# A change to a kernel

A Trainium2 kernel in raw Bass. Each change is traced through the code before it is run; then its result is given, and at the end why.

## The inputs

From the reference program:

~~~python
kernel_name = 'mk_seq_postln_d1_jaxref_r4_88f30e'
~~~

The reference program's inputs, by name, type and shape:

~~~text
L0_attn_x: float32 [16, 512, 256]
L0_attn_qkv_w: float32 [768, 256]
L0_attn_proj_w: float32 [256, 256]
L0_attn_proj_b: float32 [256]
L0_attn_slopes: float32 [16]
L0_ffn_routing_W: float32 [8, 256]
L0_ffn_expert_bias: float32 [8]
L0_ffn_sW1: float32 [256, 128]
L0_ffn_sb1: float32 [128]
L0_ffn_sW2: float32 [128, 256]
L0_ffn_sb2: float32 [256]
L0_ffn_rW1: float32 [8, 256, 128]
L0_ffn_rb1: float32 [8, 128]
L0_ffn_rW2: float32 [8, 128, 256]
L0_ffn_rb2: float32 [8, 256]
~~~

## The kernel

This version passes the check below. Parts that the changes do not touch are left out, as marked.

~~~python
from contextlib import ExitStack
import numpy as np
import concourse.bass as bass
from concourse import mybir
ALU = mybir.AluOpType
ACT = mybir.ActivationFunctionType
F32 = mybir.dt.float32
BF16 = mybir.dt.bfloat16
F16 = mybir.dt.float16
F32R = mybir.dt.float32r
AX = mybir.AxisListType.X
NB, T, C = 16, 512, 256
H, D = 16, 16
E = 8
# ... lines 15 to 44 stand in the diff
def bank_uses():
# ... lines 46 to 52 stand in the diff
def build(nc, A, out):
    with ExitStack() as ctx:
        _build(nc, ctx, A, out)
def _build(nc, ctx, A, out):
    def sb(name, shape, dt=F32):
        return ctx.enter_context(nc.sbuf_tensor(name, shape, dt))
    def ps(name, shape, dt=F32):
        return ctx.enter_context(nc.psum_tensor(name, shape, dt))
    def dr(name, shape, dt):
# ... lines 62 to 72 stand in the diff
    w2 = sb("w2", [128, 9, C])
    rw = sb("rw", [128, 2, 32])
    b1 = sb("b1", [128, 9])
    ebb = sb("ebb", [128, 4, E])
    sb2 = sb("sb2", [128, C])
    rb2 = sb("rb2", [E, C])
# ... lines 79 to 96 stand in the diff
    sc = sb("sc", [128, 2, 16])
    scr = sb("scr", [128, 2, 16])
    z = sb("z", [128, 4, C])
    x1 = [sb(f"x1_{i}", [128, 4, C]) for i in range(2)]
    x1T = [sb(f"x1T_{i}", [128, 2, T]) for i in range(2)]
# ... lines 102 to 110 left out
    th = sb("th", [128, T])
    cf = sb("cf", [128, 2, T])
    zb = sb("zb", [128, T])
    hs = [sb(f"hs{i}", [128, T]) for i in range(2)]
    pS = [ps(f"pS{i}", [128, T]) for i in range(2)]
    pT = [ps(f"pT{i}", [128, T]) for i in range(2)]
# ... lines 117 to 142 stand in the diff
    s_th, s_a, s_hs, s_z2, s_o = (sem(n) for n in ("s_th", "s_a", "s_hs", "s_z2", "s_o"))
    G = bank_uses()
    SETS = 5
    def R(i):
        return rr[:, i, :, :]
    def RB(i):
        return rm[:, i, :].rearrange("p (t a) -> p t a", a=1).broadcast_to([128, 4, E])
# ... lines 150 to 169 stand in the diff
                e.wait_ge(s_x1, b)
            e.dma_start(z[:, :, :], A["x"][b].rearrange("(t p) c -> p t c", p=128)).then_inc(l_x, 16)
        def parts_out(b, i):
            half_, side = divmod(i, 2)
            hs_ = slice(half_ * 8, half_ * 8 + 8)
# ... lines 175 to 203 stand in the diff
            e.dma_start(d_sum[g % 2][:, :], pvs[16:128:32, g % SETS, :]).then_inc(sum_w[g % 2], 16)
        def sums_in(g):
# ... lines 206 to 212 left out
        def rec_rows(g):
            e.wait_ge(rec_w[g % 2], 16 * (g // 2 + 1))
            if g > 1:
                e.wait_ge(s_att, g - 1)
# ... lines 217 to 219 left out
        def comb_out(b):
            e.wait_ge(g_free, full("comb", 0, b))
            e.dma_start(d_comb, cT[:, :]).then_inc(comb_w, 16)
# ... lines 223 to 229 stand in the diff
        load_xT(0)
        e.dma_start(rope[:, 0, :], A["k_cos"]).then_inc(l_rope, 16)
        e.dma_start(rope[:, 1, :], A["k_sin"]).then_inc(l_rope, 16)
        e.dma_start(idf[:, :], A["k_idf"]).then_inc(l_id, 16)
        load_x(0)
        e.dma_start(wp[:, :, :], A["wp"]).then_inc(l_w, 16)
        for t_, e_ in stage:
            e.dma_start(t_.rearrange("p (e c n) -> p e c n", c=2, n=128), A["w1"][:, e_]).then_inc(l_w, 16)
        e.dma_start(w2[:, :, :], A["w2"]).then_inc(l_w, 16)
        e.dma_start(rw[:, :, :], A["rwT"]).then_inc(l_w, 16)
        e.dma_start(b1[:, :], A["b1"]).then_inc(l_w, 16)
        e.dma_start(sb2[:, :], A["sb2"].rearrange("(a c) -> a c", a=1).broadcast_to([128, C])).then_inc(l_w, 16)
        for t in range(4):
            e.dma_start(ebb[:, t, :], A["eb"].rearrange("(a c) -> a c", a=1).broadcast_to([128, E])).then_inc(l_w, 16)
# ... lines 244 to 252 stand in the diff
            if s > 16 and s % 16 == 3 and s <= NT + 3:
                m_rows_in((s - 3) // 16 - 1)
# ... lines 255 to 261 left out
                if (b := due(s, EVAC + 8 + 16 * g)) >= 0:
                    rec_rows(4 * b + g)
# ... lines 264 to 273 stand in the diff
                    assemble(2 * b + i)
            if (b := due(s, XT_LOAD)) > 0:
                load_xT(b)
            if (b := due(s, NORM1 + 1 - 64)) > 0:
                load_x(b)
            if (b := due(s, NORM2 + 1)) >= 0:
                e.wait_ge(s_o, b + 1)
                e.dma_start(out[b].rearrange("(t p) c -> p t c", p=128), x1[b % 2][:, :, :]).then_inc(out_w, 16)
# ... lines 282 to 310 stand in the diff
            e.wait_ge(s_exp, 4 * w + 4)
            e.wait_ge(g_free, full("v", 1, b))
            if kt == 0 and g > 0:
                e.wait_ge(s_ev, g)
            for hh in range(4):
                h = (g % 4) * 4 + hh
                last = e.matmul(pV[32 * hh:32 * hh + 32, :], vv[b % 2][:, kt, h, :], ee[:, w % 3, hh, :],
                                start=(kt == 0), stop=(kt == 3))
            last.then_inc(s_pv, 1)
# ... lines 320 to 352 stand in the diff
            if b == 0:
                e.wait_ge(l_id, 16)
            for t in range(4):
                last = e.transpose(pG[:, t * 128:t * 128 + 128], x1[b % 2][:, t, c * 128:c * 128 + 128], idf[:, :])
            last.then_inc(g_full, 1)
        def route(b):
            bank("route", 0, b)
            e.wait_ge(g_free, full("turn", 1, b))
            for n in range(4):
                for t in range(4):
                    last = e.matmul(pG[32 * t:32 * t + 32, 0:128], rw[:, n // 2, :],
                                    x1T[n % 2][:, n // 2, t * 128:t * 128 + 128], start=(n == 0), stop=(n == 3))
            last.then_inc(g_full, 1)
        def logits(b):
            bank("logits", 0, b)
            e.transpose(pG[:, 0:128], lgT[:, :], idf[:, :]).then_inc(g_full, 1)
        def comb(b):
            bank("comb", 0, b)
            e.wait_ge(s_comb, b + 1)
# ... lines 372 to 425 stand in the diff
            if (b := due(s, ROUTE)) >= 0:
                route(b)
            if (b := due(s, ROUTE + 1)) >= 0:
                logits(b)
# ... lines 430 to 437 stand in the diff
        def link(ins):
            nonlocal links
            links += 1
            ins.then_inc(s_link, 1)
# ... lines 442 to 456 stand in the diff
            e.transpose(mT[:, i, :], mp[:, i, :, :, :].rearrange("p h a t -> p (h a t)")).then_inc(s_mT, 1)
        def reciprocals(g):
# ... lines 459 to 461 left out
            e.reciprocal(scr[:, g % 2, :], sc[:, g % 2, :]).then_inc(s_rec, 1)
        def scale_att(g):
            e.wait_ge(rec_in[g % 2], 64 * (g // 2 + 1))
            e.tensor_tensor(pvs[:, g % SETS, :], pvs[:, g % SETS, :], rb[:, g % 2, :], ALU.mult).then_inc(s_att, 1)
        def shuffle(b, i):
            e.wait_ge(g_free, full("qk", i, b))
            if 4 * b + i:
                e.wait_ge(s_part, 4 * b + i)
            e.stream_shuffle(sh[:, :], raw[:, :], SWAP).then_inc(s_sh, 1)
        def rotate(i):
            e.wait_ge(s_sh, i + 1)
            if i == 0:
                e.wait_ge(l_rope, 32)
            link(e.tensor_tensor(raw[:, :], raw[:, :], rope[:, 0, :], ALU.mult))
# ... lines 476 to 489 stand in the diff
            e.wait_ge(g_full, full("proj", j, b))
            e.tensor_tensor(zz, pG[:, :], zz, ALU.add).then_inc(g_free, 1)
            e.wait_ge(g_free, full("proj", j, b))
# ... lines 493 to 500 left out
        def norm1(b):
# ... lines 502 to 506 left out
            for t in range(4):
                last = e.tensor_scalar(x1[b % 2][:, t, :], z[:, t, :], mv[:, 0, t, 0:1], rs[:, 0, t:t + 1],
# ... lines 509 to 544 left out
        def top(b, n):
            src = (7, 11)[n]
# ... lines 547 to 559 left out
            linked()
            if n == 0:
                link(e.scalar_tensor_tensor(R(11), R(8), -1e30, R(7), ALU.mult, ALU.add))
# ... lines 563 to 583 stand in the diff
            e.wait_ge(s_x1b, b + 1)
            e.tensor_tensor(xx, pD[j][:, :, :].rearrange("p t c -> p (t c)"), xx, ALU.add).then_inc(s_z2, 1)
            e.wait_ge(s_z2, 2 * b + j + 1)
            for t in (2 * j, 2 * j + 1):
                link(e.bn_stats(st[:, 1, t, :], x1[b % 2][:, t, :]))
        def norm2(b):
            e.wait_ge(s_pow, pows(b, 1))
            for t in range(4):
# ... lines 592 to 639 stand in the diff
            for c in range(2):
                if (b := due(s, TURN[c] + 1)) >= 0:
# ... lines 642 to 644 left out
            for g in range(4):
                if (b := due(s, EVAC + 5 + 16 * g)) >= 0:
                    reciprocals(4 * b + g)
# ... lines 648 to 654 stand in the diff
            if (b := due(s, NORM1)) >= 0:
                norm1(b)
            for part in range(2):
                if (b := due(s, SOFTPLUS + part)) >= 0:
                    softplus(b, part)
            for n in range(2):
# ... lines 661 to 667 stand in the diff
            if (b := due(s, NORM2)) >= 0:
# ... lines 669 to 684 stand in the diff
            w, hh = u // 4, u % 4
            e.wait_ge(s_t, u + 1)
# ... lines 687 to 694 stand in the diff
                e.wait_ge(g_full, full("proj", 1, (g - SETS) // 4))
            e.copy(pvs[:, g % SETS, :], pV[:, :]).then_inc(s_ev, 1)
        def qk(b, i):
            e.wait_ge(g_full, full("qk", i, b))
            if 4 * b + i:
                e.wait_ge(s_part, 4 * b + i)
            e.copy(raw[:, :], pG[:, :]).then_inc(g_free, 1)
        def v(b, j):
            e.wait_ge(g_full, full("v", j, b))
            if b == 0:
                e.wait_ge(s_set, 1)
            if b > 1:
                e.wait_ge(s_pv, 16 * (b - 1))
            e.copy(vv[b % 2][:, 2 * j:2 * j + 2, :, 0:16],
                   pG[:, :].rearrange("p (k h d) -> p k h d", k=2, h=H)).then_inc(g_free, 1)
# ... lines 710 to 717 left out
        def comb(b):
# ... lines 719 to 721 left out
            e.copy(cT[:, :], pG[0:E, 0:T]).then_inc(g_free, 1)
        def up(b, x):
            n = 9 * b + x
            e.wait_ge(g_full, full("up", x, b))
            if n > 0:
                e.wait_ge(s_hs, n)
            if n == 0:
                e.wait_ge(s_w1, 1)
            e.activation(zb[:, :], pG[:, :], ACT.Identity, bias=b1[:, x:x + 1]).then_inc(g_free, 1)
            e.wait_ge(g_free, full("up", x, b))
# ... lines 732 to 744 stand in the diff
            for g in range(4):
# ... lines 746 to 755 stand in the diff
                    turn_high(b, c)
            if (b := due(s, ROUTE)) >= 0:
                route(b)
            if (b := due(s, ROUTE + 3)) >= 0:
                e.wait_ge(s_lg, b + 1)
                e.activation(R(3), R(2), ACT.Exp).then_inc(s_u, 1)
# ... lines 762 to 768 stand in the diff
        ropes = 0
        def rotate(n):
            nonlocal ropes
            def step(out_, a, b_, op):
                nonlocal ropes
                ropes += 1
                e.tensor_tensor(out_, a, b_, op).then_inc(s_rope, 1)
            e.wait_ge(s_sh, n + 1)
# ... lines 777 to 795 stand in the diff
                if b == 0:
                    e.wait_ge(l_w, 224)
                for t in range(4):
                    last = e.tensor_tensor(x1[b % 2][:, t, :], x1[b % 2][:, t, :], sb2[:, :], ALU.add)
                last.then_inc(s_x1b, 1)
            if (b := due(s, SOFTPLUS + 2)) >= 0:
# ... lines 802 to 811 stand in the diff
    f = np.float32
    t = {}
    inv = (f(1.0) / (f(10000.0) ** (np.arange(0, D, 2, dtype=f) / f(D)))).astype(f)
    fr = (np.arange(T, dtype=f)[:, None] * inv[None, :]).astype(f)
    row = np.arange(128) % D
# ... lines 817 to 833 stand in the diff
def kernel(**inputs):
# ... lines 835 to 839 left out
    wp = np.zeros((4, 4, 32, C), np.float32)
# ... lines 841 to 843 left out
    w1 = np.concatenate([i["L0_ffn_sW1"][None], i["L0_ffn_rW1"]])
# ... lines 845 to 864 left out
~~~

## The check

Each version is built for the chip and then run in the instruction-level simulator with its race detector on. The run must end, and the outputs must be finite and agree with the reference within bounds. A version can fail by a data race, a semaphore race, a deadlock, NaN or inf, wrong values, a read of memory that it has not written, or a refusal by the build. The simulator fills memory that was never written with NaN and refuses most reads of bytes that still belong to an earlier tile.

## Change 1, to the kernel above

~~~diff
--- before.py
+++ after.py
@@ -15,30 +15,29 @@
 NT = NB * 64
 LAG = 29
 PVLAG = 5
-ROWS = 116
 EPS = 1e-5
-QPART = (0, 0, 1, 1, 0, 2)
-KPART = (0, 1, 0, 1, 2, 0)
+NBOUND = 7
 SWAP = [(i // 16) * 16 + (i % 16 + 8) % 16 for i in range(32)]
-QK = (-62, -53, -44, -34)
-V = (-13, -11)
-ASSEMBLE = (-24, -2)
-XT_LOAD = -73
+QK = ((-58, -57), (-42, -41), (-26, -25), (-6, -5))
+V = ((-34, -33), (-15, -14))
+XT_LOAD = -68
+ASSEMBLE = (-31, 5)
 EVAC = 46
-PROJ = (105, 107)
-NORM1 = 110
-TURN = (112, 114)
-ROUTE = 116
-UP = (119, 134, 138, 143, 147, 152, 156, 161, 165)
-SOFTPLUS = 120
-TOP2 = 126
-COMB = 129
-NORM2 = 172
-FIRST, LAST = -73, NT + 112
-BANK = ([(("qk", i), QK[i]) for i in range(4)] + [(("v", j), V[j]) for j in range(2)]
-        + [(("proj", j), PROJ[j]) for j in range(2)] + [(("turn", c), TURN[c]) for c in range(2)]
+PROJ = ((107, 107, 108, 108), (109, 109, 111, 111))
+NORM1 = 113
+TURN = (115, 116)
+ROUTE = 117
+UP = ((120, 120), (137, 137), (141, 141), (145, 145), (149, 149), (153, 153), (157, 157), (161, 161), (165, 165))
+DOWN = 3
+SOFTPLUS = 121
+TOP2 = 128
+COMB = 131
+NORM2 = 174
+FIRST, LAST = -68, NT + 114
+BANK = ([(("qk", i), QK[i][0]) for i in range(4)] + [(("v", j), V[j][0]) for j in range(2)]
+        + [(("proj", j), PROJ[j][0]) for j in range(2)] + [(("turn", c), TURN[c]) for c in range(2)]
         + [(("route", 0), ROUTE), (("logits", 0), ROUTE + 1), (("comb", 0), COMB)]
-        + [(("up", e), UP[e]) for e in range(9)])
+        + [(("up", e), UP[e][0]) for e in range(9)])
 def due(s, at):
     b, r = divmod(s - at, 64)
     return b if r == 0 and 0 <= b < NB else -1
@@ -46,7 +45,7 @@
     order = [(job, due(s, at)) for s in range(FIRST, LAST) for job, at in BANK if due(s, at) >= 0]
     return {use: n for n, use in enumerate(order)}
 def pows(b, k):
-    order = [(b_, k_) for s in range(FIRST, LAST) for k_, at in ((0, PROJ[1] + 1), (1, UP[8] + 5)) if (b_ := due(s, at)) >= 0]
+    order = [(b_, k_) for s in range(FIRST, LAST) for k_, at in ((0, PROJ[1][-1] + 1), (1, NORM2 - 1)) if (b_ := due(s, at)) >= 0]
     return order.index((b, k)) + 1
 def downs(n):
     return 10 * (n // 9) + n % 9 + 1
@@ -62,11 +61,11 @@
         return nc.dram_tensor(name, shape, dt, kind="Internal").ap()
     def sem(name):
         return ctx.enter_context(nc.semaphore(name))
-    qa = [sb(f"qa{i}", [128, 8, T], BF16) for i in range(3)]
-    ka = [sb(f"ka{i}", [128, 8, T], BF16) for i in range(3)]
+    qa = [sb(f"qa{i}", [128, 4, T]) for i in range(3)]
+    ka = [sb(f"ka{i}", [128, 4, T]) for i in range(3)]
     ee = sb("ee", [128, 3, 4, T])
     vv = [sb(f"vv{i}", [128, 4, H, 32]) for i in range(2)]
-    xT = sb("xT", [128, 2, T])
+    xT = [sb(f"xT{i}", [128, 2, T]) for i in range(2)]
     wqkv = sb("wqkv", [128, 2, 768])
     wp = sb("wp", [128, 4, C])
     w1 = [sb(f"w1_{i}", [128, 9, 2, 128]) for i in range(2)]
@@ -79,18 +78,18 @@
     rope = sb("rope", [128, 2, T])
     raw = sb("raw", [128, T])
     sh = sb("sh", [128, T])
-    parts = sb("parts", [128, 3, T], BF16)
+    parts = sb("parts", [128, 2, T])
     idf = sb("idf", [128, 128])
-    tri = sb("tri", [128, 2, 128], BF16)
-    mA = sb("mA", [128, 2, H, 128], F16)
-    mB = sb("mB", [128, H, 128], F16)
+    tri = sb("tri", [128, 4, 128], BF16)
+    msk = sb("msk", [128, 2, 64], BF16)
+    mAB = sb("mAB", [128, 2, 8, 64], BF16)
     sl = sb("sl", [128, H])
-    slp = sb("slp", [128, 2, H])
-    slq = sb("slq", [128, 2, H], F16)
+    slb = sb("slb", [128, H], BF16)
+    slp = sb("slp", [128, 7, H])
     slc = sb("slc", [128, 1])
     negm = sb("negm", [128, 2, 4, 4])
-    mp = sb("mp", [128, 2, 4, 2, 4], BF16)
-    mT = sb("mT", [128, 2, 32], BF16)
+    mp = sb("mp", [128, 2, 4, 2, 4])
+    mT = sb("mT", [128, 2, 32])
     lgT = sb("lgT", [128, 128])
     pvs = sb("pvs", [128, 5, T])
     rb = sb("rb", [128, 2, T])
@@ -117,26 +116,26 @@
     pV = ps("pV", [128, T])
     pG = ps("pG", [128, T])
     pD = [ps(f"pD{i}", [128, 2, C]) for i in range(2)]
-    d_part = [dr(f"d_part{i}", [2, 3, H, D, T], BF16) for i in range(2)]
-    d_bias = dr("d_bias", [2, 3, 3, H, T], BF16)
-    d_m = dr("d_m", [2, 4, 4, 2, 4, 32], BF16)
+    d_part = [dr(f"d_part{i}", [2, 2, H, D, T], F32) for i in range(2)]
+    d_bias = [dr("d_qbias", [2 * NBOUND, H, T], F32), dr("d_kbias", [2 * NBOUND + 2, H, T], F32)]
+    d_m = dr("d_m", [2, 4, 4, 2, 4, 32], F32)
     d_sum = [dr(f"d_sum{i}", [4, T], F32) for i in range(2)]
     d_comb = dr("d_comb", [E, T], F32)
     d_rec = [dr(f"d_rec{i}", [4, T], F32) for i in range(2)]
-    hot, pos, pv_ = ee[:, 0, 1, 0:H], ee[:, 0, 0, 0:384], ee[:, 1, 0, 0:384]
-    pb = cf[:, :, :].rearrange("p a t -> p (a t)").bitcast(BF16)[:, 0:1536].rearrange("p (a t) -> p a t", a=3)
+    hot = ee[:, 1, 0, 0:H]
+    pos = ee[:, 0, :, :].rearrange("p a t -> p (a t)")[:, 0:30 * 64].rearrange("p (r e) -> p r e", e=64)
     stage = ((x1[0][:, :, :].rearrange("p t c -> p (t c)"), slice(0, 4)),
              (x1[1][:, :, :].rearrange("p t c -> p (t c)"), slice(4, 8)), (th[:, 0:C], slice(8, 9)))
-    l_qkv, l_xT, l_rope, l_sl, l_pos, l_ind, l_id, l_x, l_w = (
-        sem(n) for n in ("l_qkv", "l_xT", "l_rope", "l_sl", "l_pos", "l_ind", "l_id", "l_x", "l_w"))
+    l_qkv, l_xT, l_rope, l_sl, l_pos, l_id, l_x, l_w = (
+        sem(n) for n in ("l_qkv", "l_xT", "l_rope", "l_sl", "l_pos", "l_id", "l_x", "l_w"))
     b_w, comb_w, out_w, p_w = sem("b_w"), sem("comb_w"), sem("out_w"), sem("p_w")
     qk_in = [sem(f"qk_in{i}") for i in range(3)]
     m_w, m_in, sum_w, sum_in, rec_w, rec_in, cf_in = (
         [sem(f"{n}{i}") for i in range(2)] for n in ("m_w", "m_in", "sum_w", "sum_in", "rec_w", "rec_in", "cf_in"))
     s_s, s_max, s_t, s_exp, s_pv, s_ev = (sem(n) for n in ("s_s", "s_max", "s_t", "s_exp", "s_pv", "s_ev"))
     g_full, g_free, s_d = sem("g_full"), sem("g_free"), sem("s_d")
-    s_link, s_set, s_bias, s_mA, s_w1, s_rb2 = (
-        sem(n) for n in ("s_link", "s_set", "s_bias", "s_mA", "s_w1", "s_rb2"))
+    s_link, s_set, s_bias, s_slope, s_qscale, s_w1, s_w2 = (
+        sem(n) for n in ("s_link", "s_set", "s_bias", "s_slope", "s_qscale", "s_w1", "s_w2"))
     s_mT, s_sh, s_rec, s_att, s_rope, s_part = (sem(n) for n in ("s_mT", "s_sh", "s_rec", "s_att", "s_rope", "s_part"))
     s_ve, s_pow, s_x1, s_x1T, s_x1b = (sem(n) for n in ("s_ve", "s_pow", "s_x1", "s_x1T", "s_x1b"))
     s_lg, s_u, s_sp, s_act, s_comb = (sem(n) for n in ("s_lg", "s_u", "s_sp", "s_act", "s_comb"))
@@ -150,20 +149,21 @@
     def full(job, i, b):
         return G[(job, i), b] + 1
     def units_in(unit):
-        return 16 * 14 * (unit // 3 + 1)
+        return 16 * 16 * (unit // 3 + 1)
     block = ctx.enter_context(nc.Block())
     @block.sync
     def _(e):
         def bias_rows(u):
             hs_ = slice((u % 2) * 8, (u % 2) * 8 + 8)
-            e.dma_start(ka[u % 3][96:105, :, :],
-                        d_bias[0].rearrange("r p h t -> (r p) h t")[:, hs_, :]).then_inc(qk_in[u % 3], 16)
-            e.dma_start(qa[u % 3][105:114, :, :],
-                        d_bias[1].rearrange("r p h t -> (r p) h t")[:, hs_, :]).then_inc(qk_in[u % 3], 16)
+            for dst, src in ((qa[u % 3], d_bias[0]), (ka[u % 3], d_bias[1])):
+                for half_ in range(2):
+                    r0 = 64 * half_ + 48
+                    e.dma_start(dst[r0:r0 + (14 if src is d_bias[0] else 16), :, :],
+                                src[:, hs_].rearrange("r (a c) t -> c r a t", c=2)[half_]).then_inc(qk_in[u % 3], 16)
         def load_xT(b):
-            if b:
-                e.wait_ge(g_full, full("v", 1, b - 1))
-            e.dma_start(xT[:, :, :], A["xT"].rearrange("(c p) n -> p c n", p=128)[:, :, b * T:(b + 1) * T]
+            if b > 1:
+                e.wait_ge(g_full, full("qk", 3, b - 2))
+            e.dma_start(xT[b % 2][:, :, :], A["xT"].rearrange("(c p) n -> p c n", p=128)[:, :, b * T:(b + 1) * T]
                         ).then_inc(l_xT, 16)
         def load_x(b):
             if b:
@@ -175,29 +175,33 @@
             e.wait_ge(s_part, 4 * b + i + 1)
             if b > 1:
                 e.wait_ge(qk_in[(2 * (b - 2) + half_) % 3], units_in(2 * (b - 2) + half_))
-            for p in range(3):
-                e.dma_start(d_part[b % 2][side, p, hs_].rearrange("h d t -> (h d) t"), parts[:, p, :]).then_inc(p_w, 16)
+            e.dma_start(d_part[b % 2][side].rearrange("p h d t -> h d p t")[hs_].rearrange("h d p t -> (h d) p t"),
+                        parts[:, :, :]).then_inc(p_w, 16)
         def assemble(u):
             if u > 2:
                 e.wait_ge(s_t, 32 * (u - 2))
             if u == 0:
-                e.wait_ge(b_w, 48)
+                e.wait_ge(b_w, 32)
             bias_rows(u)
             hs_ = slice((u % 2) * 8, (u % 2) * 8 + 8)
-            e.wait_ge(p_w, 48 * (2 * u + 2))
+            e.wait_ge(p_w, 16 * (2 * u + 2))
             for side in range(2):
                 dst = (qa, ka)[side][u % 3]
-                for n, p in enumerate((QPART, KPART)[side]):
-                    e.dma_start(dst[16 * n:16 * n + 16, :, :],
-                                d_part[u // 2 % 2][side, p, hs_].rearrange("h d t -> d h t")).then_inc(qk_in[u % 3], 16)
+                for n, p in enumerate(((0, 0, 1), (0, 1, 0))[side]):
+                    for half_ in range(2):
+                        r0 = 64 * half_ + 16 * n
+                        e.dma_start(dst[r0:r0 + 16, :, :],
+                                    d_part[u // 2 % 2][side, p, hs_].rearrange("(a c) d t -> c d a t", c=2)[half_]
+                                    ).then_inc(qk_in[u % 3], 16)
         def m_out(g):
             e.wait_ge(s_mT, g + 1)
             e.dma_start(d_m[g % 2].rearrange("a h p t i -> (a h p t) i"), mT[:, g % 2, :]).then_inc(m_w[g % 2], 16)
         def m_rows_in(g):
-            i, u, h0 = g % 2, g // 2, (g % 2) * 4
+            i, u = g % 2, g // 2
             e.wait_ge(m_w[i], 16 * (g // 2 + 1))
             for j in range(4):
-                e.dma_start(qa[u % 3][114:116, h0 + j, :].rearrange("p (t a i) -> p t a i", t=4, a=4),
+                r0 = 64 * (j % 2) + 62
+                e.dma_start(qa[u % 3][r0:r0 + 2, 2 * i + j // 2, :].rearrange("p (t a i) -> p t a i", t=4, a=4),
                             d_m[i][:, j].rearrange("a p t i -> p t a i")).then_inc(m_in[i], 16)
         def sums_out(g):
             e.wait_ge(s_ev, g + 1)
@@ -223,7 +227,7 @@
         def cf_load(b, x):
             n = 8 * b + x - 1
             if n > 1:
-                e.wait_ge(s_a, 9 * ((n - 2) // 8) + (n - 2) % 8 + 2)
+                e.wait_ge(s_a, n - 1)
             e.wait_ge(comb_w, 16 * (b + 1))
             e.dma_start(cf[:, x % 2, :], d_comb[x - 1:x].broadcast_to([128, T])).then_inc(cf_in[x % 2], 16)
         e.dma_start(wqkv[:, :, :], A["qkv_wT"].rearrange("(c p) n -> p c n", p=128)).then_inc(l_qkv, 16)
@@ -244,9 +248,8 @@
         e.dma_start(rb2[:, :], A["rb2"]).then_inc(l_w, 16)
         e.dma_start(wkey[:, :, :], A["k_key"]).then_inc(l_w, 16)
         e.wait_ge(s_bias, 1)
-        for p in range(3):
-            e.dma_start(d_bias[:, :, p].rearrange("s r h (c e) -> (h c) (s r) e", c=8),
-                        pb[:, p, 0:384].rearrange("p (k e) -> p k e", k=6)).then_inc(b_w, 16)
+        e.dma_start(d_bias[0].rearrange("r h (c e) -> (h c) r e", c=8), pos[:, 0:14, :]).then_inc(b_w, 16)
+        e.dma_start(d_bias[1].rearrange("r h (c e) -> (h c) r e", c=8), pos[:, 14:30, :]).then_inc(b_w, 16)
         for s in range(FIRST, LAST):
             if s > 16 and s % 16 == 1 and s <= NT + 1:
                 m_out((s - 1) // 16 - 1)
@@ -264,10 +267,10 @@
             if (b := due(s, COMB + 1)) >= 0:
                 comb_out(b)
             for x in range(1, 9):
-                if (b := due(s, COMB + 3 if x < 3 else UP[x - 2] + 2)) >= 0:
+                if (b := due(s, COMB + 3 if x < 3 else UP[x - 2][-1] + 2)) >= 0:
                     cf_load(b, x)
             for i in range(4):
-                if (b := due(s, QK[i] + 6)) >= 0:
+                if (b := due(s, QK[i][-1] + 6)) >= 0:
                     parts_out(b, i)
             for i in range(2):
                 if (b := due(s, ASSEMBLE[i])) >= 0:
@@ -282,29 +285,38 @@
         e.wait_ge(out_w, 16 * NB)
     @block.tensor
     def _(e):
-        def scores(s):
-            u, h, t = s // 32, (s // 4) % 16, s % 4
-            qs = slice(t * 128, t * 128 + 128)
+        def score_wait(s):
+            u = s // 32
             e.wait_ge(qk_in[u % 3], units_in(u))
-            if s == 0:
-                e.wait_ge(l_ind, 96)
-                e.wait_ge(s_set, 1)
             if s > 1:
                 e.wait_ge(s_max, s - 1)
-            e.matmul(pS[s % 2][:, :], qa[u % 3][0:114, h % 8, qs], ka[u % 3][0:114, h % 8, :], start=True, stop=False)
-            e.matmul(pS[s % 2][:, qs], tri[:, 1, :], mB[:, h, :], start=False, stop=True).then_inc(s_s, 1)
-        def turned_scores(u):
-            g, kt, hh = u // 16, (u % 16) // 4, u % 4
-            un, h = u // 32, (g % 4) * 4 + hh
-            ks = slice(kt * 128, kt * 128 + 128)
+        def score_rows(s):
+            u, i, t, hh = s // 32, (s // 8) % 4, (s % 8) // 2, s % 2
+            r = slice(64 * hh, 64 * hh + 62)
+            e.matmul(pS[s % 2][:, :], qa[u % 3][r, i, t * 128:t * 128 + 128].bitcast(F32R),
+                     ka[u % 3][r, i, :].bitcast(F32R), start=True, stop=False)
+        def score_block(s, a):
+            i, t, hh = (s // 8) % 8, (s % 8) // 2, s % 2
+            r, c0 = slice(64 * hh, 64 * hh + 64), t * 128 + 64 * a
+            last = e.matmul(pS[s % 2][:, c0:c0 + 64], tri[r, a, :], mAB[r, 1, i, :], start=False, stop=(a == 1))
+            if a == 1:
+                last.then_inc(s_s, 1)
+        def turned_wait(u):
+            g = u // 16
             e.wait_ge(m_in[g % 2], 64 * (g // 2 + 1))
-            if u == 0:
-                e.wait_ge(s_mA, 1)
             if u > 1:
                 e.wait_ge(s_exp, u - 1)
-            e.matmul(pT[u % 2][:, :], ka[un % 3][0:ROWS, h % 8, ks], qa[un % 3][0:ROWS, h % 8, :], start=True, stop=False)
-            e.matmul(pT[u % 2][:, ks], tri[:, 0, :], mA[:, 0, h, :], start=False, stop=False)
-            e.matmul(pT[u % 2][:, ks], tri[:, 0, :], mA[:, 1, h, :], start=False, stop=True).then_inc(s_t, 1)
+        def turned_rows(u):
+            un, kt, i, hh = u // 32, (u % 16) // 4, (u // 16 % 2) * 2 + (u % 4) // 2, u % 2
+            r = slice(64 * hh, 64 * hh + 64)
+            e.matmul(pT[u % 2][:, :], ka[un % 3][r, i, kt * 128:kt * 128 + 128].bitcast(F32R),
+                     qa[un % 3][r, i, :].bitcast(F32R), start=True, stop=False)
+        def turned_block(u, a):
+            kt, i, hh = (u % 16) // 4, (u // 16 % 4) * 2 + (u % 4) // 2, u % 2
+            r, c0 = slice(64 * hh, 64 * hh + 64), kt * 128 + 64 * a
+            last = e.matmul(pT[u % 2][:, c0:c0 + 64], tri[r, 2 + a, :], mAB[r, 0, i, :], start=False, stop=(a == 1))
+            if a == 1:
+                last.then_inc(s_t, 1)
         def weighted_values(w):
             g, kt = w // 4, w % 4
             b = g // 4
@@ -320,33 +332,38 @@
         def bank(job, i, b):
             if G[(job, i), b]:
                 e.wait_ge(g_free, G[(job, i), b])
-        def qk(b, i):
+        def qk(b, i, c):
             half_, side = divmod(i, 2)
             col = side * 256 + half_ * 128
-            bank("qk", i, b)
-            e.wait_ge(l_xT, 16 * (b + 1))
-            if b == 0:
-                e.wait_ge(l_qkv, 16)
-            e.matmul(pG[:, :], wqkv[:, 0, col:col + 128], xT[:, 0, :], start=True, stop=False)
-            e.matmul(pG[:, :], wqkv[:, 1, col:col + 128], xT[:, 1, :], start=False, stop=True).then_inc(g_full, 1)
-        def v(b, j):
-            bank("v", j, b)
-            for t in range(2):
-                for c in range(2):
-                    last = e.matmul(pG[:, t * C:(t + 1) * C], xT[:, c, (2 * j + t) * 128:(2 * j + t + 1) * 128],
-                                    wqkv[:, c, 512:768], start=(c == 0), stop=(c == 1))
-            last.then_inc(g_full, 1)
-        def proj(b, j):
-            bank("proj", j, b)
-            e.wait_ge(s_att, 4 * b + 4)
-            if b == 0:
-                e.wait_ge(l_w, 224)
-            for t in range(2):
-                for g in range(4):
-                    last = e.matmul(pG[:, t * C:(t + 1) * C],
-                                    pvs[:, (4 * b + g) % SETS, (2 * j + t) * 128:(2 * j + t + 1) * 128],
-                                    wp[:, g, :], start=(g == 0), stop=(g == 3))
-            last.then_inc(g_full, 1)
+            if c == 0:
+                bank("qk", i, b)
+                e.wait_ge(l_xT, 16 * (b + 1))
+                if b == 0:
+                    e.wait_ge(s_qscale, 1)
+            last = e.matmul(pG[:, :], wqkv[:, c, col:col + 128], xT[b % 2][:, c, :], start=(c == 0), stop=(c == 1))
+            if c == 1:
+                last.then_inc(g_full, 1)
+        def v(b, j, t):
+            if t == 0:
+                bank("v", j, b)
+            for c in range(2):
+                last = e.matmul(pG[:, t * C:(t + 1) * C], xT[b % 2][:, c, (2 * j + t) * 128:(2 * j + t + 1) * 128],
+                                wqkv[:, c, 512:768], start=(c == 0), stop=(c == 1))
+            if t == 1:
+                last.then_inc(g_full, 1)
+        def proj(b, j, n):
+            if n == 0:
+                bank("proj", j, b)
+                e.wait_ge(s_att, 4 * b + 4)
+                if b == 0:
+                    e.wait_ge(l_w, 224)
+            t = n // 2
+            for g in (2 * (n % 2), 2 * (n % 2) + 1):
+                last = e.matmul(pG[:, t * C:(t + 1) * C],
+                                pvs[:, (4 * b + g) % SETS, (2 * j + t) * 128:(2 * j + t + 1) * 128],
+                                wp[:, g, :], start=(g == 0), stop=(g == 3))
+            if n == 3:
+                last.then_inc(g_full, 1)
         def turn(b, c):
             bank("turn", c, b)
             e.wait_ge(s_x1, b + 1)
@@ -372,54 +389,73 @@
             for t in range(4):
                 last = e.transpose(pG[0:E, t * 128:t * 128 + 128], R(10)[:, t, :], idf[:, :])
             last.then_inc(g_full, 1)
-        def up(b, x):
-            bank("up", x, b)
-            e.wait_ge(g_free, full("turn", 1, b))
-            if b == 0:
-                e.wait_ge(s_w1, 1)
-            for c in range(2):
-                for k, (i, j) in enumerate(((0, 0), (0, 1), (1, 0))):
-                    last = e.matmul(pG[:, :], w1[i][:, x, c, :].bitcast(F32R), x1T[j][:, c, :].bitcast(F32R),
-                                    start=(c == 0 and k == 0), stop=(c == 1 and k == 2))
-            last.then_inc(g_full, 1)
-        def down(b, x):
+        def up(b, x, c):
+            if c == 0:
+                bank("up", x, b)
+                e.wait_ge(g_free, full("turn", 1, b))
+                if b == 0:
+                    e.wait_ge(s_w1, 1)
+            for k, (i, j) in enumerate(((0, 0), (0, 1), (1, 0))):
+                last = e.matmul(pG[:, :], w1[i][:, x, c, :].bitcast(F32R), x1T[j][:, c, :].bitcast(F32R),
+                                start=(c == 0 and k == 0), stop=(c == 1 and k == 2))
+            if c == 1:
+                last.then_inc(g_full, 1)
+        def down(b, x, half_):
             n = 9 * b + x
-            e.wait_ge(s_hs, n + 1)
-            if x == 0 and b > 0:
-                e.wait_ge(s_z2, 2 * b)
-            for t in range(4):
+            if half_ == 0:
+                e.wait_ge(s_hs, n + 1)
+                if n == 0:
+                    e.wait_ge(s_w2, 1)
+                if x == 0 and b > 0:
+                    e.wait_ge(s_z2, 2 * b)
+            for t in (2 * half_, 2 * half_ + 1):
                 last = e.matmul(pD[t // 2][:, t % 2, :], hs[n % 2][:, t * 128:t * 128 + 128], w2[:, x, :],
                                 start=(x == 0 and t % 2 == 0), stop=False, skip_group_check=True)
-            last.then_inc(s_d, 1)
+            if half_ == 1:
+                last.then_inc(s_d, 1)
         def down_bias(b):
-            if b == 0:
-                e.wait_ge(s_rb2, 1)
             for t in range(4):
                 last = e.matmul(pD[t // 2][:, t % 2, :], cT[:, t * 128:t * 128 + 128], rb2[:, :],
                                 start=False, stop=True, skip_group_check=True)
             last.then_inc(s_d, 1)
+        def step(s):
+            u = s - LAG
+            if 0 <= s < NT:
+                if s == 0:
+                    e.wait_ge(s_slope, 4)
+                score_wait(s)
+                score_rows(s)
+            if 0 <= u < NT:
+                turned_wait(u)
+                turned_rows(u)
+            for a in range(2):
+                if 0 <= s < NT:
+                    score_block(s, a)
+                if 0 <= u < NT:
+                    turned_block(u, a)
         for s in range(FIRST, LAST):
-            if 0 <= s < NT:
-                scores(s)
-            if 0 <= s - LAG < NT:
-                turned_scores(s - LAG)
+            step(s)
             w, r = divmod(s - LAG - PVLAG, 4)
             if r == 0 and 0 <= w < NT // 4:
                 weighted_values(w)
             for x in range(9):
-                if (b := due(s, UP[x] + 3)) >= 0:
-                    down(b, x)
-                    if x == 8:
-                        down_bias(b)
+                for half_ in range(2):
+                    if (b := due(s, UP[x][-1] + DOWN + half_)) >= 0:
+                        down(b, x, half_)
+                if x == 8 and (b := due(s, UP[x][-1] + DOWN + 2)) >= 0:
+                    down_bias(b)
             for i in range(4):
-                if (b := due(s, QK[i])) >= 0:
-                    qk(b, i)
+                for c in range(2):
+                    if (b := due(s, QK[i][c])) >= 0:
+                        qk(b, i, c)
             for j in range(2):
-                if (b := due(s, V[j])) >= 0:
-                    v(b, j)
+                for t in range(2):
+                    if (b := due(s, V[j][t])) >= 0:
+                        v(b, j, t)
             for j in range(2):
-                if (b := due(s, PROJ[j])) >= 0:
-                    proj(b, j)
+                for n in range(4):
+                    if (b := due(s, PROJ[j][n])) >= 0:
+                        proj(b, j, n)
             for c in range(2):
                 if (b := due(s, TURN[c])) >= 0:
                     turn(b, c)
@@ -430,8 +466,9 @@
             if (b := due(s, COMB)) >= 0:
                 comb(b)
             for x in range(9):
-                if (b := due(s, UP[x])) >= 0:
-                    up(b, x)
+                for c in range(2):
+                    if (b := due(s, UP[x][c])) >= 0:
+                        up(b, x, c)
     @block.vector
     def _(e):
         links = 0
@@ -442,15 +479,15 @@
         def linked():
             e.wait_ge(s_link, links)
         def row_max(s):
-            g, j, t = s // 16, (s // 4) % 4, s % 4
+            g, j, t = s // 16, (s % 16) // 8 * 2 + s % 2, (s % 8) // 2
             e.wait_ge(s_s, s + 1)
             e.tensor_reduce(negm[:, g % 2, j, t:t + 1], pS[s % 2][:, :], AX, ALU.max, negate=True).then_inc(s_max, 1)
         def m_split(g):
             i = g % 2
             e.wait_ge(s_max, 16 * g + 16)
-            link(e.tensor_copy(mp[:, i, :, 0, :], negm[:, i, :, :]))
-            linked()
-            link(e.tensor_tensor(mp[:, i, :, 1, :], negm[:, i, :, :], mp[:, i, :, 0, :], ALU.subtract))
+            link(e.tensor_copy(mp[:, i, :, 0, :].bitcast(F32R), negm[:, i, :, :]))
+            linked()
+            link(e.tensor_tensor(mp[:, i, :, 1, :].bitcast(F32R), negm[:, i, :, :], mp[:, i, :, 0, :], ALU.subtract))
             linked()
             if g > 1:
                 e.wait_ge(m_w[i], 16 * (g // 2))
@@ -476,14 +513,12 @@
             link(e.tensor_tensor(sh[:, :], sh[:, :], rope[:, 1, :], ALU.mult))
             linked()
             if i:
-                e.wait_ge(p_w, 48 * i)
-            link(e.tensor_tensor(parts[:, 0, :], raw[:, :], sh[:, :], ALU.add))
+                e.wait_ge(p_w, 16 * i)
             link(e.tensor_tensor(raw[:, :], raw[:, :], sh[:, :], ALU.add))
             linked()
-            link(e.tensor_tensor(parts[:, 1, :], raw[:, :], parts[:, 0, :], ALU.subtract))
-            link(e.tensor_tensor(raw[:, :], raw[:, :], parts[:, 0, :], ALU.subtract))
-            linked()
-            e.tensor_tensor(parts[:, 2, :], raw[:, :], parts[:, 1, :], ALU.subtract).then_inc(s_part, 1)
+            link(e.tensor_copy(parts[:, 0, :].bitcast(F32R), raw[:, :]))
+            linked()
+            e.tensor_tensor(parts[:, 1, :].bitcast(F32R), raw[:, :], parts[:, 0, :], ALU.subtract).then_inc(s_part, 1)
         def residual(b, j):
             zz = z[:, 2 * j:2 * j + 2, :].rearrange("p t c -> p (t c)")
             e.wait_ge(l_x, 16 * (b + 1))
@@ -563,21 +598,18 @@
             else:
                 link(e.tensor_tensor(R(10), R(8), R(9), ALU.add))
                 linked()
-                e.scalar_tensor_tensor(R(10), R(10), 0.5, R(7), ALU.mult, ALU.mult).then_inc(s_comb, 1)
+                e.tensor_tensor(R(10), R(10), R(7), ALU.mult).then_inc(s_comb, 1)
         def gate(b, x):
             n = 9 * b + x
             h_ = hs[n % 2]
-            e.wait_ge(g_free, full("up", x, b))
-            if n > 1:
-                e.wait_ge(s_d, downs(n - 2))
+            e.wait_ge(s_th, n + 1)
             if x == 0:
-                e.tensor_scalar(h_[:, :], zb[:, :], 0.5, None, ALU.mult).then_inc(s_a, 1)
+                if n > 1:
+                    e.wait_ge(s_d, downs(n - 2))
+                e.scalar_tensor_tensor(h_[:, :], th[:, :], 1.0, zb[:, :], ALU.add, ALU.mult).then_inc(s_hs, 1)
             else:
-                e.wait_ge(cf_in[x % 2], 16 * (4 * b + (x + 1) // 2))
-                e.tensor_tensor(h_[:, :], zb[:, :], cf[:, x % 2, :], ALU.mult).then_inc(s_a, 1)
-            e.wait_ge(s_a, n + 1)
-            e.wait_ge(s_th, n + 1)
-            e.scalar_tensor_tensor(h_[:, :], th[:, :], 1.0, h_[:, :], ALU.add, ALU.mult).then_inc(s_hs, 1)
+                e.wait_ge(s_a, 8 * b + x)
+                e.scalar_tensor_tensor(h_[:, :], th[:, :], 1.0, h_[:, :], ALU.add, ALU.mult).then_inc(s_hs, 1)
         def residual2(b, j):
             xx = x1[b % 2][:, 2 * j:2 * j + 2, :].rearrange("p t c -> p (t c)")
             e.wait_ge(s_d, 10 * (b + 1))
@@ -592,48 +624,58 @@
                 last = e.tensor_scalar(x1[b % 2][:, t, :], x1[b % 2][:, t, :], mv[:, 1, t, 0:1], rs[:, 1, t:t + 1],
                                        ALU.subtract, ALU.mult)
             last.then_inc(s_o, 1)
-        def spread(dst, m, p):
-            v_ = tri[:, m, :].rearrange("p (a j) -> p a j", a=1).broadcast_to([128, H, 128])
-            c_ = slq[:, p, :].rearrange("p (h a) -> p h a", a=1).broadcast_to([128, H, 128])
-            return e.tensor_tensor(dst, v_, c_, ALU.mult)
         for i in range(2):
             e.memset(vv[i][:, :, :, 16:32], 1.0)
         e.memset(half[:, 0, :], -0.5)
         e.memset(half[:, 1, :], 0.5).then_inc(s_set, 1)
-        e.wait_ge(l_sl, 32)
-        link(e.tensor_scalar(slp[:, 0, :], sl[:, :], -32.0, None, ALU.mult))
+        def P(n):
+            return slp[:, n, :]
+        e.wait_ge(l_sl, 48)
+        link(e.tensor_scalar(P(0), sl[:, :], 32.0, None, ALU.mult))
         linked()
-        link(e.tensor_scalar(slq[:, 0, :], slp[:, 0, :], 65504.0, -65504.0, ALU.min, ALU.max))
+        link(e.tensor_copy(slb[:, :], P(0)))
+        link(e.tensor_tensor(P(1), P(0), P(0), ALU.mult))
         linked()
-        link(e.tensor_tensor(slp[:, 1, :], slp[:, 0, :], slq[:, 0, :], ALU.subtract))
+        link(e.tensor_scalar(P(1), P(1), 1e-37, None, ALU.is_le))
+        link(e.tensor_copy(P(2), slb[:, :]))
         linked()
-        link(e.tensor_scalar(slq[:, 1, :], slp[:, 1, :], 65504.0, -65504.0, ALU.min, ALU.max))
+        link(e.tensor_tensor(P(3), P(0), P(1), ALU.add))
         linked()
-        spread(mB[:, :, :], 0, 0).then_inc(s_set, 1)
+        link(e.tensor_tensor(P(4), P(2), P(1), ALU.add))
+        link(e.reciprocal(P(5), P(3)))
+        linked()
+        link(e.tensor_tensor(P(5), P(4), P(5), ALU.mult))
+        link(e.reciprocal(P(6), P(4)))
+        linked()
+        link(e.scalar_tensor_tensor(P(6), P(3), 0.25, P(6), ALU.mult, ALU.mult))
+        e.wait_ge(l_qkv, 16)
+        for c in range(2):
+            q_ = wqkv[:, c, 0:256].rearrange("p (h d) -> p h d", h=H)
+            last = e.tensor_tensor(q_, q_, P(5).rearrange("p (h a) -> p h a", a=1).broadcast_to([128, H, D]), ALU.mult)
+        last.then_inc(s_qscale, 1)
         e.wait_ge(l_pos, 32)
-        link(e.tensor_tensor(hot, sl[:, :], hot, ALU.mult))
+        link(e.tensor_tensor(hot, P(2), hot, ALU.mult))
         linked()
         link(e.tensor_reduce(slc[:, :], hot, AX, ALU.add))
         linked()
-        link(e.tensor_scalar(pv_, pos, slc[:, 0:1], 32.0, ALU.mult, ALU.mult))
-        linked()
-        link(e.tensor_copy(pb[:, 0, 0:384], pv_))
-        linked()
-        link(e.tensor_tensor(pv_, pv_, pb[:, 0, 0:384], ALU.subtract))
-        linked()
-        link(e.tensor_copy(pb[:, 1, 0:384], pv_))
-        linked()
-        e.tensor_tensor(pb[:, 2, 0:384], pv_, pb[:, 1, 0:384], ALU.subtract).then_inc(s_bias, 1)
+        e.tensor_scalar(pos[:, 0:7, :], pos[:, 0:7, :], slc[:, 0:1], None, ALU.mult)
+        e.tensor_scalar(pos[:, 21:28, :], pos[:, 21:28, :], slc[:, 0:1], None, ALU.mult).then_inc(s_bias, 1)
+        for half_ in range(2):
+            r = slice(64 * half_, 64 * half_ + 64)
+            c_ = slp[r, 2, :].rearrange("p (i c a) -> p c i a", c=2, a=1)[:, half_].broadcast_to([64, 8, 64])
+            for k in range(2):
+                m_ = msk[r, k, :].rearrange("p (a j) -> p a j", a=1).broadcast_to([64, 8, 64])
+                e.tensor_tensor(mAB[r, k, :, :], m_, c_, ALU.mult).then_inc(s_slope, 1)
         for s in range(FIRST, LAST):
             if 0 <= s < NT:
                 row_max(s)
             if s > 0 and s % 16 == 0 and s <= NT:
                 m_split(s // 16 - 1)
             for x in range(9):
-                if (b := due(s, UP[x] + 1)) >= 0:
+                if (b := due(s, UP[x][-1] + 2)) >= 0:
                     gate(b, x)
             for j in range(2):
-                if (b := due(s, PROJ[j] + 1)) >= 0:
+                if (b := due(s, PROJ[j][-1] + 1)) >= 0:
                     residual(b, j)
                     if j == 1:
                         variances(0)
@@ -648,7 +690,7 @@
                 if (b := due(s, EVAC + 10 + 16 * g)) >= 0:
                     scale_att(4 * b + g)
             for i in range(4):
-                if (b := due(s, QK[i] + 1)) >= 0:
+                if (b := due(s, QK[i][-1] + 1)) >= 0:
                     shuffle(b, i)
                     if b == 0:
                         rotate(i)
@@ -661,7 +703,7 @@
                 if (b := due(s, TOP2 + n)) >= 0:
                     top(b, n)
             for j in range(2):
-                if (b := due(s, UP[8] + 4 + j)) >= 0:
+                if (b := due(s, NORM2 - 2 + j)) >= 0:
                     residual2(b, j)
                     if j == 1:
                         variances(1)
@@ -669,16 +711,13 @@
                 norm2(b)
             if s == -20:
                 e.wait_ge(l_w, 224)
-                for p in range(2):
-                    last = spread(mA[:, p, :, :], 1, p)
-                last.then_inc(s_mA, 1)
                 for t_, e_ in stage:
                     w_ = [w[:, e_, :, :].rearrange("p e c n -> p (e c n)") for w in w1]
                     link(e.tensor_copy(w_[0].bitcast(F32R), t_))
                     linked()
                     last = e.tensor_tensor(w_[1].bitcast(F32R), t_, w_[0], ALU.subtract)
                 last.then_inc(s_w1, 1)
-                e.tensor_scalar(rb2[:, :], rb2[:, :], 2.0, None, ALU.mult).then_inc(s_rb2, 1)
+                e.tensor_scalar(w2[:, :, :], w2[:, :, :], 0.5, None, ALU.mult).then_inc(s_w2, 1)
     @block.scalar
     def _(e):
         def exps(u):
@@ -687,8 +726,9 @@
             if w > 2:
                 e.wait_ge(s_pv, w - 2)
             if u == 0:
-                e.wait_ge(s_bias, 1)
-            e.activation(ee[:, w % 3, hh, :], pT[u % 2][:, :], ACT.Exp, scale=0.25).then_inc(s_exp, 1)
+                e.wait_ge(b_w, 32)
+            h = (u // 16 % 4) * 4 + hh
+            e.activation(ee[:, w % 3, hh, :], pT[u % 2][:, :], ACT.Exp, scale=slp[:, 6, h:h + 1]).then_inc(s_exp, 1)
         def evacuate(g):
             e.wait_ge(s_pv, 4 * g + 4)
             if g >= SETS:
@@ -732,13 +772,9 @@
             e.activation(th[:, :], zb[:, :], ACT.Tanh, scale=0.5).then_inc(s_th, 1)
         e.dma_start(sl[:, :], A["slopes"].rearrange("(a h) -> a h", a=1).broadcast_to([128, H])).then_inc(l_sl, 16)
         e.dma_start(tri[:, :, :], A["k_tri"]).then_inc(l_sl, 16)
+        e.dma_start(msk[:, :, :], A["k_msk"]).then_inc(l_sl, 16)
         e.dma_start(hot, A["k_hot"]).then_inc(l_pos, 16)
         e.dma_start(pos, A["k_pos"]).then_inc(l_pos, 16)
-        for i in range(3):
-            e.dma_start(qa[i][96:105, :, :], A["k_qind"].rearrange("r (a t) -> r a t", a=1).broadcast_to([9, 8, T])
-                        ).then_inc(l_ind, 16)
-            e.dma_start(ka[i][105:116, :, :], A["k_kind"].rearrange("r (a t) -> r a t", a=1).broadcast_to([11, 8, T])
-                        ).then_inc(l_ind, 16)
         for s in range(FIRST, LAST):
             if 0 <= s - LAG < NT:
                 exps(s - LAG)
@@ -746,10 +782,10 @@
                 if (b := due(s, EVAC + 16 * g)) >= 0:
                     evacuate(4 * b + g)
             for i in range(4):
-                if (b := due(s, QK[i])) >= 0:
+                if (b := due(s, QK[i][-1])) >= 0:
                     qk(b, i)
             for j in range(2):
-                if (b := due(s, V[j])) >= 0:
+                if (b := due(s, V[j][-1])) >= 0:
                     v(b, j)
             for c in range(2):
                 if (b := due(s, TURN[c])) >= 0:
@@ -762,7 +798,7 @@
             if (b := due(s, COMB)) >= 0:
                 comb(b)
             for x in range(9):
-                if (b := due(s, UP[x])) >= 0:
+                if (b := due(s, UP[x][-1])) >= 0:
                     up(b, x)
     @block.gpsimd
     def _(e):
@@ -777,19 +813,28 @@
             step(raw[:, :], raw[:, :], rope[:, 0, :], ALU.mult)
             step(sh[:, :], sh[:, :], rope[:, 1, :], ALU.mult)
             e.wait_ge(s_rope, ropes)
-            e.wait_ge(p_w, 48 * n)
-            step(parts[:, 0, :], raw[:, :], sh[:, :], ALU.add)
+            e.wait_ge(p_w, 16 * n)
             step(raw[:, :], raw[:, :], sh[:, :], ALU.add)
             e.wait_ge(s_rope, ropes)
-            step(parts[:, 1, :], raw[:, :], parts[:, 0, :], ALU.subtract)
-            step(raw[:, :], raw[:, :], parts[:, 0, :], ALU.subtract)
+            ropes += 1
+            e.tensor_copy(parts[:, 0, :].bitcast(F32R), raw[:, :]).then_inc(s_rope, 1)
             e.wait_ge(s_rope, ropes)
-            e.tensor_tensor(parts[:, 2, :], raw[:, :], parts[:, 1, :], ALU.subtract).then_inc(s_part, 1)
+            e.tensor_tensor(parts[:, 1, :].bitcast(F32R), raw[:, :], parts[:, 0, :], ALU.subtract).then_inc(s_part, 1)
+        def weigh(b, x):
+            n = 9 * b + x
+            e.wait_ge(g_free, full("up", x, b))
+            if n > 1:
+                e.wait_ge(s_d, downs(n - 2))
+            e.wait_ge(cf_in[x % 2], 16 * (4 * b + (x + 1) // 2))
+            e.tensor_tensor(hs[n % 2][:, :], zb[:, :], cf[:, x % 2, :], ALU.mult).then_inc(s_a, 1)
         def rstd(b, k):
             e.wait_ge(s_ve, pows(b, k))
             e.tensor_tensor(rs[:, k, :], ve[:, k, :], half[:, 0, 0:4], ALU.pow).then_inc(s_pow, 1)
         for s in range(FIRST, LAST):
-            if (b := due(s, PROJ[1] + 1)) >= 0:
+            for x in range(1, 9):
+                if (b := due(s, UP[x][-1] + 1)) >= 0:
+                    weigh(b, x)
+            if (b := due(s, PROJ[1][-1] + 1)) >= 0:
                 rstd(b, 0)
             if (b := due(s, TURN[1] + 1)) >= 0:
                 e.wait_ge(g_full, full("turn", 1, b))
@@ -802,10 +847,10 @@
                 e.wait_ge(s_sp, b + 1)
                 e.tensor_tensor(R(7).rearrange("p t e -> p (t e)"), R(6).rearrange("p t e -> p (t e)"), half[:, 1, :],
                                 ALU.pow).then_inc(s_act, 1)
-            if (b := due(s, UP[8] + 5)) >= 0:
+            if (b := due(s, NORM2 - 1)) >= 0:
                 rstd(b, 1)
             for i in range(4):
-                if (b := due(s, QK[i] + 1)) > 0:
+                if (b := due(s, QK[i][-1] + 1)) > 0:
                     rotate(4 * b + i)
 def tables():
     bf = mybir.dt.np(BF16)
@@ -817,17 +862,21 @@
     t["k_cos"] = np.ascontiguousarray(np.cos(fr).astype(f)[:, row % 8].T)
     sign = np.where(row < 8, f(-1), f(1))[:, None]
     t["k_sin"] = np.ascontiguousarray(np.sin(fr).astype(f)[:, row % 8].T * sign)
-    j = np.arange(128)
     t["k_hot"] = (np.arange(128)[:, None] // 8 == np.arange(H)[None, :]).astype(f)
-    t["k_tri"] = np.stack([(j[None, :] <= j[:, None]), (j[:, None] < j[None, :])], 1).astype(bf)
-    x = np.arange(T)
-    kv = np.stack([(x - 128 * (r + 1)) * (x // 128 == r) for r in range(3)])
-    qv = np.stack([-(x - 128 * (r + 1)) * (x // 128 > r) for r in range(3)])
-    pos = np.stack([kv, qv]).reshape(6, 8, 64).transpose(1, 0, 2).reshape(8, 384)
-    t["k_pos"] = np.tile(pos, (16, 1)).astype(f)
-    t["k_qind"] = np.repeat(np.stack([x // 128 > r for r in range(3)]), 3, 0).astype(bf)
-    t["k_kind"] = np.concatenate([np.repeat(np.stack([x // 128 == r for r in range(3)]), 3, 0),
-                                  np.ones((2, T), bool)]).astype(bf)
+    k = np.arange(64)
+    below = k[:, None] < k[None, :]
+    tri = np.zeros((64, 4, 128), bool)
+    for a in range(2):
+        tri[:, a, 64 * a:64 * a + 64] = below
+        tri[:, 2 + a, 64 * a:64 * a + 64] = k[None, :] <= k[:, None]
+    t["k_tri"] = np.tile(tri, (2, 1, 1)).astype(bf)
+    t["k_msk"] = -np.tile(np.stack([below, k[None, :] <= k[:, None]], 1), (2, 1, 1)).astype(f)
+    t["k_msk"] = t["k_msk"].astype(bf)
+    c, r, e = np.arange(8)[:, None, None], np.arange(NBOUND)[None, :, None], np.arange(64)[None, None, :]
+    above = np.broadcast_to(c > r, (8, NBOUND, 64))
+    here = np.broadcast_to(c == r, (8, NBOUND, 64))
+    pos = np.concatenate([above, -(64 * (c - r - 1) + e) * above, (e - 64) * here, here, np.ones((8, 2, 64))], 1)
+    t["k_pos"] = np.tile(pos, (16, 1, 1)).astype(f)
     t["k_idf"] = np.eye(128, dtype=f)
     t["k_key"] = np.broadcast_to((8 - np.arange(E)).astype(f), (128, 4, E)).copy()
     return t
~~~

### Trace

1. Inventory.
   - Constants: qk, v and proj jobs become multi-step; ASSEMBLE, TURN, COMB and NORM2 move.
   - qa/ka become [128,4,512] fp32 with two heads stacked at partitions 0 and 64. xT is doubled, parts has two planes, and tri/msk/mAB replace mA/mB.
   - DRAM: d_part becomes F32, d_bias two tensors, d_m F32.
   - Setup: pos and hot sit in ee. s_slope, s_qscale and s_w2 are added; l_ind, s_mA and s_rb2 are dropped.
   - Sync: the counts for p_w, b_w and qk_in, and the cf_load wait.
   - Tensor: row-tiled F32R scores. Vector: slopes, masks and gate. Scalar: per-head exp scale. GpSimd: `weigh`.
   - tables(): new k_tri, k_msk and k_pos.

2. Space. qa and ka keep 8192 B each (4·512·4). xT adds 4096, parts 1024, tri 512, msk+mAB 2304, slp/mp/mT about 600. mA and mB give back 12288. The total shrinks.

3. DMA counts.
   - `bias_rows` issues 2·2 and `assemble` 2·3·2, so 16 per unit; `units_in` has 16*16.
   - `parts_out` issues one, p_w is 16 each, and the waits are 16*(2u+2) and 16*n.
   - b_w is two, with wait 32. l_sl is three (sl, tri, msk), with wait 48. l_w is 14·16=224.

4. Can a partial p_w count pass early? Parts of batch b go out at -51, -35, -19, 1; assembles run at -31 and 5. At -31 exactly 4b+2 are issued, at 5 exactly 4b+4. Each wait asks for the full total, so no later DMA can fill it.

5. Is qa[u%3] overwritten early? assemble(u) waits `s_t, 32*(u-2)`, all turned scores of unit u-3. For u=2b+1 that is tensor step 64b-4, and the assemble is at 64b+5. q bias rows end at 48+14=62; m rows take 62:64. `score_rows` reads 0:62, so m_rows_in during scores touches other partitions.

6. Head mapping. s gives pair (s//8)%4, t=(s%8)//2, half s%2. row_max j=(s%16)//8*2+s%2: s=0→0, s=1→1, s=8→2, s=15→3 with t=3. m_rows_in writes pair 2i+j//2 at half j%2. turned u has pair (u//16%2)*2+(u%4)//2, half u%2. exps uses h=(u//16%4)*4+u%4. All agree.

7. Bias algebra. k_pos has 7+7+7+7+2=30 rows. q rows are slope·above and -(64(c-r-1)+e)·above; k rows are (e-64)·here and slope·here. The product for c_q>c_k is slope·(k-q). Rows 0:7 and 21:28 are the scaled ones. Diagonal: tri `k<q` times `-(j<=k)` counts -(q-j), and the turned form has the mirrored pair. k chunk 7 has no above query, so seven boundaries suffice.

8. Scale. q weights are multiplied by P4/P3, the bias uses bf16 slope P2, and exp uses 0.25·P3/P4. The product restores both terms. For a zero slope, P1=1 keeps the reciprocals finite. Each dependent P has `linked()` before it. slb keeps the slope exact in bf16, and the position integers stay below 512.

9. Row tiles and PSUM. Could two row tiles write one bank? The Trainium skill's PSUM page says different row tiles in one bank collide. pS[s%2] takes only half s%2 and pT[u%2] only half u%2. With u=s-29 the parities differ, but the banks do too. `s_max >= s-1` and `s_exp >= u-1` guard reuse.

10. pG interleaving. Occupied steps mod 64: qk 6-7, 22-23, 38-39, 58-59; v 30-31, 49-50; proj 43-44, 45-47; turn 51, 52; route 53, 54; up 56, 9, 13, 17, 21, 25, 29, 33, 37; comb 3. No job starts inside another, so order by first step equals g_full order.

11. Setup lifetimes. pos is ee[:,0] elements 0:1920 of 2048; hot is in ee[:,1]. exps at u=0 waits `b_w, 32`, and both DMAs follow s_bias, which follows the P6 writes. s_slope reaches 4 from four multiplies, and the vector queue waited l_sl before them, which covers tri. qk(0) waits s_qscale, behind `l_qkv, 16`. rb2 needs only its load, and tensor waited l_w in proj.

12. xT reuse. load_xT(b) waits g_full of qk 3 of b-2. v 1 is at -14 and qk 3 at -5, so qk 3 is the last reader.

13. Gate.
   - weigh writes hs after `g_free` (zb ready), s_d of n-2 and cf_in; gate waits `s_a, 8*b+x`, and eight increments per batch match.
   - cf_load waits n-1, the weigh of job n-2: n=2 waits 1.
   - up(n) waits s_hs n, which implies weigh n-1 has read zb.
   - Factor: (1+th)·zb·cf with w2 halved; comb lost 0.5 and rb2 lost 2. w2 is guarded by s_w2.

14. Deadlock? gate at UP+2 needs weigh at UP+1; an earlier gpsimd rotate needs shuffle on vector at its own earlier step. cf_load(1,2) at 134 precedes UP[1]=137. At 116, turn 1 needs turn 0 freed at 115/116; the tensor `step(116)` that feeds row_max(116) is issued first. proj 1 at 109 needs residual 0 at vector step 109, likewise after step(109). The g_free line for turn is left out.

15. rstd order: pows uses 112 and NORM2-1=173; variances run at 112 and 173 too. down x=8 is at 168, 169, its bias at 170, residual2 at 172. LAST covers 960+175=1135<1138.

16. Legality. Mask operands share start partition 64·half and broadcast to [64,8,64]. F32R operands arrive by DMA from F32 DRAM; the values were rounded at `parts[...].bitcast(F32R)` and `mp[...].bitcast(F32R)`. Would the build want an F32R producer? The Trainium skill does not say. Slope and integer rows are short mantissas, so no value depends on it.

17. Precision. Three hi/lo products replace six bf16 ones. The max is shared by numerator and sum, so its error cancels. Up projections already use this split.

18. Weighing. No ordering or count fault was found. The riskiest new access is the row-tiled F32R score pair, closed by the parity of `pS[s % 2]` and `r = slice(64 * hh, ...)`. Residual risks are a build rule on F32R producers and the small loss of precision. A pass is expected.

Verdict before the run: it passes the check (chance of passing: 77 in 100).

### Result

The version passed the check.

## Why change 1 passed

A near version failed with a data race:

~~~text
RaceCondition: Single-core race (core 0)
WRITE(xT) without proper synchronization with prior op READ(xT) which is PE instruction #15, but this WRITE is only synchronized with PE instructions through #14. The current op is SDMA packets on HWDGE queue of SP (qSPDynamicHW) engines 0,1,2,3,4,5,6,7,8,9,10,11,12,13,14,15 (#41 on engine 0).
Prior Instruction I-2645 :  PE Matmult wait:S[s_qscale]>=1 out=[dt.float32@pG_set:[[512, 128], [1, 512]]] in=[dt.float32@xT_set:[[1024, 128], [1, 512]], dt.float32@wqkv_set+384:[[1536, 128], [1, 128]]] start_tensor_calc=True stop_tensor_calc=False tile_size=(128, 128) tile_position=(0, 0) 
[cut]
~~~

From that version to this one (the hunks that bear on the fault; one other is left out):

~~~diff
--- before.py
+++ after.py
@@ -19,8 +19,8 @@
 NBOUND = 7
 SWAP = [(i // 16) * 16 + (i % 16 + 8) % 16 for i in range(32)]
-QK = ((-56, -55), (-40, -39), (-24, -23), (-8, -7))
-V = ((-36, -35), (-20, -19))
-XT_LOAD = -70
-ASSEMBLE = (-29, 6)
+QK = ((-58, -57), (-42, -41), (-26, -25), (-6, -5))
+V = ((-34, -33), (-15, -14))
+XT_LOAD = -68
+ASSEMBLE = (-31, 5)
 EVAC = 46
 PROJ = ((107, 107, 108, 108), (109, 109, 111, 111))
@@ -66,5 +66,5 @@
     ee = sb("ee", [128, 3, 4, T])
     vv = [sb(f"vv{i}", [128, 4, H, 32]) for i in range(2)]
-    xT = sb("xT", [128, 2, T])
+    xT = [sb(f"xT{i}", [128, 2, T]) for i in range(2)]
     wqkv = sb("wqkv", [128, 2, 768])
     wp = sb("wp", [128, 4, C])
@@ -162,7 +162,7 @@
                                 src[:, hs_].rearrange("r (a c) t -> c r a t", c=2)[half_]).then_inc(qk_in[u % 3], 16)
         def load_xT(b):
-            if b:
-                e.wait_ge(g_full, full("v", 1, b - 1))
-            e.dma_start(xT[:, :, :], A["xT"].rearrange("(c p) n -> p c n", p=128)[:, :, b * T:(b + 1) * T]
+            if b > 1:
+                e.wait_ge(g_full, full("qk", 3, b - 2))
+            e.dma_start(xT[b % 2][:, :, :], A["xT"].rearrange("(c p) n -> p c n", p=128)[:, :, b * T:(b + 1) * T]
                         ).then_inc(l_xT, 16)
         def load_x(b):
@@ -341,5 +341,5 @@
                 if b == 0:
                     e.wait_ge(s_qscale, 1)
-            last = e.matmul(pG[:, :], wqkv[:, c, col:col + 128], xT[:, c, :], start=(c == 0), stop=(c == 1))
+            last = e.matmul(pG[:, :], wqkv[:, c, col:col + 128], xT[b % 2][:, c, :], start=(c == 0), stop=(c == 1))
             if c == 1:
                 last.then_inc(g_full, 1)
@@ -348,5 +348,5 @@
                 bank("v", j, b)
             for c in range(2):
-                last = e.matmul(pG[:, t * C:(t + 1) * C], xT[:, c, (2 * j + t) * 128:(2 * j + t + 1) * 128],
+                last = e.matmul(pG[:, t * C:(t + 1) * C], xT[b % 2][:, c, (2 * j + t) * 128:(2 * j + t + 1) * 128],
                                 wqkv[:, c, 512:768], start=(c == 0), stop=(c == 1))
             if t == 1:
~~~

The place most easily broken is the reuse of `xT`. In this version `qk(b, 3)` at -6, -5 runs after `v(b, 1)` at -15, -14, so `qk` 3 is the batch's last reader. `load_xT` waits `full("qk", 3, b - 2)` and writes `xT[b % 2]`, the buffer that batch b-2 used. PE matmuls complete in program order, so that count covers all earlier readers too.

The near version also had `qk` 3 last (-8, -7, against `v` 1 at -20, -19). It had one `xT`, and its wait was `full("v", 1, b - 1)`. Batch 0 issues 2+2+4+2+4 = 14 matmuls up to the end of `v` 1, which matches "only synchronized with PE instructions through #14". Instruction #15 reads `wqkv_set+384` with start true and waits `s_qscale`. Column 384 is 256+128, so it is `qk(0, 3, 0)`. The write is therefore very likely `load_xT(1)`, due at -70+64 = -6.

In the kernel before the change, the same `v` wait was sound because `V = (-13, -11)` came after the last `QK`, -34.

The deciding rule is that a DMA overwrite of a buffer that matmuls read must wait on the last reader's completion. It comes from the message and the code, and the Trainium skill's PSUM page adds in-order matmul completion.

The trace in hindsight. The forecast was right. Step 12 decided it: it found `qk` 3 at -5 after `v` 1 at -14 and matched the wait to that last reader. The near run failed at exactly this point. Step 18 named the F32R score pair as riskiest, but step 12 had already closed the `xT` reuse.

The recount agrees on 16 DMAs per unit, 14 on `l_w`, 1920 of 2048 elements, turned step 64b-4, and 1135 against 1138.

Step 14 rested partly on the left-out `g_free` line for `turn`. Step 16 left the builder's view of F32R producers open, and step 17 left the precision open. The pass settles all three for this checker. Chip behaviour is not run.

To carry over. When a schedule change moves the readers of a buffer that a DMA refills, find the last reader under the new step numbers and check that the refill's wait names that job and the right batch for the number of buffers.
